# A change to a kernel

A Trainium2 kernel in raw Bass. Each change is traced through the code before it is run; then its result is given, and at the end why.

## The inputs

The reference program's inputs, by name, type and shape:

~~~text
x: float32 [32, 512, 512]
cond_1024: float32 [32, 512]
mask_BxS_bk0: bool [32, 512]
L0_cond_ada_w: float32 [512, 1536]
L0_cond_ada_b: float32 [1536]
L0_cond_ssm_w1: float32 [512, 512]
L0_cond_ssm_b1: float32 [512]
L0_cond_ssm_w2: float32 [512, 512]
L0_cond_ssm_b2: float32 [512]
L0_cond_bwd_w1: float32 [512, 512]
L0_cond_bwd_b1: float32 [512]
L0_cond_bwd_w2: float32 [512, 512]
L0_cond_bwd_b2: float32 [512]
L0_cond_ffada_w: float32 [512, 1536]
L0_cond_ffada_b: float32 [1536]
L0_cond_ff_w1: float32 [512, 1024]
L0_cond_ff_b1: float32 [1024]
L0_cond_ff_w2: float32 [1024, 512]
L0_cond_ff_b2: float32 [512]
~~~

## The kernel

This version passes the check below. Parts that the changes do not touch are left out, as marked.

~~~python
from contextlib import ExitStack
import concourse.bass as bass
from concourse import mybir
F32 = mybir.dt.float32
BF16 = mybir.dt.bfloat16
F32R = mybir.dt.float32r
U32 = mybir.dt.uint32
I32 = mybir.dt.int32
U8 = mybir.dt.uint8
ALU = mybir.AluOpType
ACT = mybir.ActivationFunctionType
AX = mybir.AxisListType
P = 128
EPS = 1e-6
DMA = 16
FREE = 1
def build(nc, x, cond, mask, ada_w, ada_b, ssm_w1, ssm_b1, ssm_w2, ssm_b2, bwd_w1, bwd_b1, bwd_w2, bwd_b2,
          ffada_w, ffada_b, ff_w1, ff_b1, ff_w2, ff_b2, out):
    B, S, D = x.shape
    T = B * S
    K = D // P
    J = S // P
    HID = ff_w1.shape[1]
    M = HID // P
# ... lines 25 to 27 left out
    assert HID == 2 * D and S == D and J == K and J * B == P == C and T < 1 << 23 and FEW < C // J
# ... lines 29 to 31 left out
    with ctx:
        def sb(name, shape, dt=F32):
            return ctx.enter_context(nc.sbuf_tensor(name, shape, dt))
        def sem(name):
            return ctx.enter_context(nc.semaphore(name))
        w1_hi = sb("w1_hi", [P, K, HID], F32R)
        w1_lo = sb("w1_lo", [P, K, HID], F32R)
        w2_hi = sb("w2_hi", [P, M, D], F32R)
        w2_lo = sb("w2_lo", [P, M, D], F32R)
# ... lines 41 to 44 left out
        full = sb("full", [P, 4, S])
        xhat = sb("xhat", [P, J, D])
        stage = sb("stage", [P, 3, K, D])
        stage_raw = stage[:, 0:2, :, :].rearrange("p c k d -> p (c k d)")
        region = sb("region", [P, 24, 512])
        xg = region[:, 0:4, :]
        tab_ln = region[:, 4:12, :].rearrange("p (j t) d -> p j (t d)", j=J)
        tab_out = region[:, 12:20, :].rearrange("p (j t) d -> p j (t d)", j=J)
        xr = region[:, 20:24, :]
        x_sb = [region[:, 0:4, :], region[:, 4:8, :]]
        gate_sb = [region[:, 8:10, :], region[:, 10:12, :]]
        o_sb = [region[:, 12:16, :], region[:, 16:20, :]]
# ... lines 57 to 65 stand in the diff
        before = halves[:, 0:P]
        totals_before = halves[:, P:2 * P]
        ident = sb("ident", [P, P])[:, :]
        upto = sb("upto", [P, P], BF16)
        ones = sb("ones", [P, P], BF16)
        mask_bf = sb("mask_bf", [P, C], BF16)
        totals = sb("totals", [P, P], BF16)
        total = sb("total", [P, 1])
        finder = sb("finder", [P, P])
# ... lines 75 to 80 left out
        mod_b = sb("mod_b", [P, B + 1, 2, K])
# ... lines 82 to 99 left out
        is_none = full[:, 1, 0:C]
        ps_o = [ctx.enter_context(nc.psum_tensor(f"ps_o{j}", [P, 512], F32)) for j in range(J)]
        ps_h = [ctx.enter_context(nc.psum_tensor(f"ps_h{i}", [P, 512], F32)) for i in range(2)]
        ps_x = [ctx.enter_context(nc.psum_tensor(f"ps_x{i}", [P, 512], F32)) for i in range(2)]
        compact = nc.dram_tensor("compact_rows", [T + S, D], F32).ap()
        table_ln = nc.dram_tensor("table_ln", [B, 2 * D], F32).ap()
        table_out = nc.dram_tensor("table_out", [B, 2 * D], F32).ap()
        table_b = nc.dram_tensor("table_b", [B, 2 * D], F32).ap()
        x_rows = x.rearrange("b s d -> (b s) d")
        x_tiles = x.rearrange("b (p j) d -> b p j d", j=J)
        out_tiles = out.rearrange("b (p j) d -> b p j d", j=J)
# ... lines 111 to 118 stand in the diff
        dve_step = sem("dve_step")
        mask_ready, totals_ps, totals_ready, ranks_ps = (
            sem("mask_ready"), sem("totals_ps"), sem("totals_ready"), sem("ranks_ps"))
# ... lines 122 to 129 stand in the diff
        class Pipe:
            def __init__(self, tag):
                self.stats_done = sem(f"{tag}_stats_done")
                self.mean_done = sem(f"{tag}_mean_done")
                self.var_ready = sem(f"{tag}_var_ready")
                self.rstd_ready = sem(f"{tag}_rstd_ready")
                self.xhat_ready = sem(f"{tag}_xhat_ready")
                self.x_turned = sem(f"{tag}_x_turned")
                self.y_hi_ready = sem(f"{tag}_y_hi_ready")
# ... lines 139 to 143 left out
                self.out_ready = sem(f"{tag}_out_ready")
# ... lines 145 to 149 left out
        a_stored, a_filled = sem("a_stored"), sem("a_filled")
# ... lines 151 to 159 left out
        def wait_alone(eng, semaphore, value):
            eng.wait_ge(semaphore, value)
            eng.sem_inc(waited, 1)
        def runs_of(eng):
            eng.wait_ge(runs_ready, 1)
            return eng.value_load(runs[0:1, 0:1], min_val=1, max_val=C // J - 1)
        @block.sync
        def _(sp):
            with nc.allow_non_contiguous_dma(reason="four mask bytes, single biases"):
                sp.dma_start(mask_u8[:, :].rearrange("p (b j) -> p b j", j=J),
# ... lines 170 to 184 stand in the diff
            raw = raw_w1.rearrange("p (k t) d -> p k t d", k=K)
            sp.dma_start(raw[:, :, 0, :], ssm_w1.rearrange("(k p) n -> p k n", p=P)).then_inc(raw_w1_in, DMA)
            sp.dma_start(raw[:, :, 1, :], bwd_w1.rearrange("(k p) n -> p k n", p=P)).then_inc(raw_w1_in, DMA)
            with nc.allow_non_contiguous_dma(reason="single biases"):
                sp.dma_start(b1_a[:, 0:HALF], ssm_b1.rearrange("(m p) -> p m", p=P)).then_inc(b1_in, DMA)
                sp.dma_start(b1_a[:, HALF:M], bwd_b1.rearrange("(m p) -> p m", p=P)).then_inc(b1_in, DMA)
# ... lines 191 to 209 stand in the diff
            fill_end = sp.value_load(runs[0:1, 1:2], min_val=FEW + 1, max_val=C // J + 1)
            with sp.Fori(end + 1, fill_end) as i:
                sp.dma_start(compact_blocks[bass.ds(i, 1)].rearrange("o p j d -> (o p) j d"), stage[:, 2, :, :]
                             ).then_inc(a_filled, DMA)
            def load_row(s, u):
                sp.dma_start(x_sb[u], x_tiles[bass.ds(s, 1)].rearrange("o p j d -> (o p) j d")
# ... lines 216 to 221 stand in the diff
            sp.wait_ge(a.xhat_ready, J * end + J)
            load_row(0, 0)
            load_row(1, 1)
            for c in range(2):
# ... lines 226 to 232 stand in the diff
                    sp.wait_ge(b.out_ready, J * s + J)
                    sp.dma_start(out_tiles[bass.ds(s, 1)].rearrange("o p j d -> (o p) j d"), o_sb[u]
                                 ).then_inc(b_stored[u], DMA)
                    load_row((s + 2) % B, u)
            for u in range(2):
                sp.wait_ge(b_stored[u], DMA * (B // 2) + FREE)
                sp.wait_ge(b_x_in[u], DMA * (B // 2 + 1))
                sp.wait_ge(b_gate_in[u], DMA * (B // 2 + 1))
        @block.gpsimd
        def _(pool):
            def count_up(to, pattern, base, per_partition):
                nc.gpsimd.iota(to, pattern=pattern, base=base, channel_multiplier=per_partition,
                               allow_small_or_imprecise_dtypes=True).then_inc(consts_set, 1)
            count_up(diff, [[1, P]], 0, -1)
            nc.gpsimd.memset(ident, 0.0).then_inc(zeros_set, 1)
# ... lines 248 to 252 left out
            nc.gpsimd.affine_select(out=ident, in_=ident, compare_op=ALU.not_equal, fill=1.0, base=0,
                                    pattern=[[-1, P]], channel_multiplier=1).then_inc(ident_ready, 1)
            def power(pipe, t):
                pool.wait_ge(pipe.var_ready, t + 1)
                nc.gpsimd.tensor_tensor(out=rstd[:, :], in0=var_eps[:, :], in1=minus_half[:, :],
                                        op=ALU.pow).then_inc(pipe.rstd_ready, 1)
            def gather(to, table, index, done):
                nc.gpsimd.indirect_dma_start(out=to, out_offset=None, in_=table,
                                             in_offset=bass.IndirectOffsetOnAxis(ap=index, axis=0)).then_inc(done, DMA)
            def gather_x(t):
                wait_alone(pool, a_idx_ln, t + 1)
                for j in range(J):
                    gather(xg[:, j, :], x_rows, idx_ln[:, 0, j:j + 1], a_x_in)
            def gather_modulation():
                for j in range(J):
                    gather(tab_ln[:, j, :], table_ln, idx_ln[:, 1, j:j + 1], a_tab_in)
            def gather_residual(i):
# ... lines 270 to 298 stand in the diff
                    nc.gpsimd.indirect_dma_start(
                        out=x_sb[u][:, j, :], out_offset=None, in_=compact[0:blocks * S, :],
# ... lines 301 to 310 stand in the diff
                with pool.Fori(0, B // 2) as i:
                    for u in range(2):
                        s = 2 * i + u
                        wait_alone(pool, b_idx_over, s + 2)
                        overlay(1 - u, i + 1 + u, blocks)
                        power(b, s + 1)
            with pool.If(end <= FEW - 1):
                overlay_rest(FEW)
            with pool.Else():
                overlay_rest(C // J)
        @block.scalar
        def _(act):
            act.wait_ge(cond_in, DMA)
            nc.scalar.activation(silu_sb, cond_sb, ACT.Silu).then_inc(silu_done, 1)
            def cut_w1(raw):
# ... lines 326 to 334 stand in the diff
                for m in range(M):
                    act.wait_ge(pipe.h_summed, M * s + m + 1)
                    if m >= 2:
                        act.wait_ge(pipe.h_lo_ready, M * s + m - 1)
                    nc.scalar.activation(full[:, m % 2, :], ps_h[m % 2][:, :], func, bias=b1[:, m:m + 1])
                    nc.scalar.activation(h_hi[:, m, :], ps_h[m % 2][:, :], func,
                                         bias=b1[:, m:m + 1]).then_inc(pipe.h_hi_ready, 1)
            def cut_input(pipe, t, u):
                for k in range(K):
                    act.wait_ge(pipe.x_turned, K * t + k + 1)
                    if k >= 2:
                        act.wait_ge(pipe.y_lo_ready, K * t + k - 1)
                    for to in (full[:, 2 + k % 2, :], y_hi[:, k, :]):
                        if u is None:
                            last = nc.scalar.activation(to, ps_x[k % 2][:, :], ACT.Copy)
                        else:
# ... lines 351 to 359 stand in the diff
                cut_hidden(a, i, b1_a, ACT.Gelu)
                cut_input(a, i + 1, None)
            cut_hidden(a, end, b1_a, ACT.Gelu)
            act.wait_ge(ff_w1_in, DMA)
            cut_w1(stage_raw)
# ... lines 365 to 372 stand in the diff
                    cut_hidden(b, s, b1_b, ACT.Gelu_apprx_tanh)
                    act.wait_ge(b_mod_cur, s + 2)
                    cut_input(b, s + 1, 1 - u)
        @block.vector
        def _(dve):
            steps = [0]
            def link(ins):
                steps[0] += 1
                ins.then_inc(dve_step, 1)
                dve.wait_ge(dve_step, steps[0])
            dve.sem_inc(gated, FREE)
# ... lines 384 to 389 left out
            dve.wait_ge(totals_ps, 1)
            link(nc.vector.tensor_copy(total[:, :], ps_x[1][:, 0:1]))
            nc.vector.tensor_scalar(totals[:, :], ones[:, :], total[:, 0:1], None, ALU.mult).then_inc(totals_ready, 1)
            nc.vector.tensor_scalar(totals_before, before, total[:, 0:1], None,
                                    ALU.mult).then_inc(totals_ready, 1)
            bits_j, bits_s = J.bit_length() - 1, S.bit_length() - 1
            link(nc.vector.tensor_copy(col_bits[:, 0:1], col_no[:, :]))
            nc.vector.tensor_scalar(col_bits[:, 1:2], col_bits[:, 0:1], bits_j, bits_s, ALU.logical_shift_right,
# ... lines 398 to 403 stand in the diff
            link(nc.vector.tensor_tensor(edges[:, 0:1], edges[:, 1:2], total[:, :], ALU.subtract))
            link(nc.vector.tensor_copy(finder[:, P - 1:P], col_bits[:, 0:1]))
            def own(ins, steps, count):
                ins.then_inc(steps, 1)
                wait_alone(dve, steps, count)
            def choose_columns(t, column_of, scratch):
                own(nc.vector.tensor_scalar(scratch, slot_no[:, :], edges[:, 1:2], None, ALU.is_lt),
                    slot_cols, 3 * t + 1)
                own(nc.vector.scalar_tensor_tensor(out=column_of, in0=slot_no[:, :], scalar=edges[:, 0:1],
                                                   in1=scratch, op0=ALU.is_ge, op1=ALU.mult), slot_cols, 3 * t + 2)
                own(nc.vector.tensor_scalar(edges[:, :], edges[:, :], -float(S), None, ALU.add),
                    slot_cols, 3 * t + 3)
            def find_tokens(t, ps, scratch):
# ... lines 417 to 422 left out
                own(nc.vector.tensor_reduce(place[:, :], upto_slot, AX.X, ALU.add), places_read, 4 * t + 2)
                tok = tok_no[:, bass.ds(J * t, J)]
                own(nc.vector.scalar_tensor_tensor(out=tok, in0=place[:, :], scalar=float(J),
                                                      in1=found[:, :, P - 1], op0=ALU.mult, op1=ALU.add), places_read, 4 * t + 3)
                nc.vector.tensor_scalar(slots[:, :], slots[:, :], float(S), None, ALU.add)
                own(nc.vector.tensor_scalar(row_no[:, bass.ds(J * t, J)], tok, bits_s, None,
                                               ALU.logical_shift_right), places_read, 4 * t + 4)
            def copy_numbers(to, t):
                nc.vector.tensor_copy(to[:, 0, :], tok_no[:, bass.ds(J * t, J)])
# ... lines 432 to 439 stand in the diff
            link(nc.vector.tensor_copy(runs_f[0:1, 0:1], ps_h[0][0:1, P:P + 1]))
            link(nc.vector.tensor_scalar(runs_f[0:1, 1:2], runs_f[0:1, 0:1], float(S + 1), float(S - 1),
                                         ALU.max, ALU.add))
            link(nc.vector.tensor_scalar(runs_f[0:1, 2:3], runs_f[0:1, 1:2], 1.0 / S, -(S - 1) / (2.0 * S) - 1.0,
                                         ALU.mult, ALU.add))
            link(nc.vector.tensor_copy(runs[0:1, 0:1], runs_f[0:1, 2:3]))
            link(nc.vector.tensor_copy(runs_f[0:1, 3:4], runs[0:1, 0:1]))
            link(nc.vector.tensor_scalar(runs_f[0:1, 4:5], runs_f[0:1, 3:4], float(FEW - 1), float(C // J - FEW),
                                         ALU.is_gt, ALU.mult))
            link(nc.vector.tensor_scalar(runs[0:1, 1:2], runs_f[0:1, 4:5], float(FEW + 1), None, ALU.add))
            link(nc.vector.tensor_scalar(runs_f[0:1, 5:6], runs_f[0:1, 3:4], -float(S), None, ALU.mult))
            link(nc.vector.tensor_tensor(runs_f[0:1, 5:6], runs_f[0:1, 5:6], runs_f[0:1, 0:1], ALU.add))
            link(nc.vector.tensor_scalar(runs[0:1, 3:4], runs_f[0:1, 5:6], 1.0, None, ALU.max))
            link(nc.vector.tensor_scalar(runs_f[0:1, 3:4], runs_f[0:1, 3:4], 1.0, None, ALU.add))
            nc.vector.tensor_tensor(runs[0:1, 2:3], runs[0:1, 1:2], runs_f[0:1, 3:4],
                                    ALU.subtract).then_inc(runs_ready, 1)
            link(nc.vector.tensor_scalar(is_none, mask_bf[:, :], -(NONE + 1.0), NONE, ALU.mult, ALU.add))
            link(nc.vector.tensor_tensor(over_no[:, 0:C], ps_h[1][:, 0:C], is_none, ALU.add))
            link(nc.vector.memset(over_no[:, C:C + J], int(NONE)))
            def statistics(pipe, t, tokens):
                for j in range(J):
                    nc.vector.bn_stats(stats[:, j, :], tokens[:, j, :]).then_inc(pipe.stats_done, 1)
                wait_alone(dve, pipe.stats_done, J * t + J)
                for j in range(J):
                    nc.vector.bn_aggr(mean_var[:, j, :], stats[:, j, :]).then_inc(pipe.mean_done, 1)
                dve.wait_ge(pipe.mean_done, J * t + J)
                nc.vector.tensor_scalar(var_eps[:, :], mean_var[:, :, 1], EPS, None, ALU.add).then_inc(pipe.var_ready, 1)
            def normal(j, tokens):
                return nc.vector.tensor_scalar(xhat[:, j, :], tokens[:, j, :], mean_var[:, j, 0:1], rstd[:, j:j + 1],
                                               ALU.subtract, ALU.mult)
            def low_input(pipe, t):
                for k in range(K):
                    dve.wait_ge(pipe.y_hi_ready, K * t + k + 1)
                    nc.vector.tensor_tensor(y_lo[:, k, :], full[:, 2 + k % 2, :], y_hi[:, k, :].bitcast(F32),
                                            ALU.subtract).then_inc(pipe.y_lo_ready, 1)
            def low_hidden(pipe, s, between):
                for m in range(M):
                    dve.wait_ge(pipe.h_hi_ready, M * s + m + 1)
                    nc.vector.tensor_tensor(h_lo[:, m, :], full[:, m % 2, :], h_hi[:, m, :].bitcast(F32),
                                            ALU.subtract).then_inc(pipe.h_lo_ready, 1)
                    between(m)
            def low_w1(raw, chunks):
                for k in range(K):
# ... lines 483 to 493 stand in the diff
                    dve.wait_ge(a_scaled, 2 * J * t + j + 1)
                    nc.vector.tensor_tensor(xhat[:, j, :], xhat[:, j, :], tab_ln[:, j, 0:D],
                                            ALU.mult).then_inc(a_scaled, 1)
                for j in range(J):
                    dve.wait_ge(a_scaled, 2 * J * t + J + j + 1)
                    nc.vector.tensor_tensor(xhat[:, j, :], xhat[:, j, :], tab_ln[:, j, D:2 * D],
                                            ALU.add).then_inc(a.xhat_ready, 1)
            def statistics_a(t):
                dve.wait_ge(a_x_in, J * DMA * t + J * DMA)
                statistics(a, t, xg)
            def normal_a(t):
# ... lines 505 to 539 stand in the diff
                dve.wait_ge(a_res_in, 2 * J * DMA * i + 2 * J * DMA)
                for j in range(J):
                    nc.vector.tensor_tensor(xr[:, j, :], xr[:, j, :], tab_out[:, j, D:2 * D],
                                            ALU.add).then_inc(a_biased, 1)
                dve.wait_ge(a.o_summed, i + 1)
                for j in range(J):
                    nc.vector.tensor_tensor(tab_out[:, j, 0:D], ps_o[j][:, :], tab_out[:, j, 0:D],
                                            ALU.mult).then_inc(gated, 1)
                for j in range(J):
                    dve.wait_ge(gated, J * i + j + 1 + FREE)
                    dve.wait_ge(a_biased, J * i + j + 1)
                    nc.vector.tensor_tensor(xr[:, j, :], xr[:, j, :], tab_out[:, j, 0:D],
                                            ALU.add).then_inc(a.out_ready, 1)
            end = runs_of(dve)
            with dve.Fori(0, end) as i:
                copy_numbers(idx_out, i).then_inc(a_idx_out, 1)
                def between(m):
                    if m == 1:
                        find_tokens(i + 2, ps_x[0][:, :], full[:, 3, :])
# ... lines 559 to 565 left out
                low_input(a, i + 1)
                wait_alone(dve, a.y_lo_ready, K * i + 2 * K)
                choose_columns(i + 3, full[:, 2, :], full[:, 3, :])
                new_rows(i)
            def copy_current(t, u):
                nc.vector.tensor_copy(idx_over[:, :], over_no[:, bass.ds(J * t, J)]).then_inc(b_idx_over, 1)
                nc.vector.tensor_copy(mod_cur[:, u, :, :], mod_b[:, bass.ds(t, 1), :, :].rearrange(
# ... lines 573 to 581 left out
            def add_bias(u):
                for j in range(J):
                    nc.vector.tensor_tensor(x_sb[u][:, j, :], x_sb[u][:, j, :], gate_sb[u][:, 1, :],
                                            ALU.add).then_inc(b_based, 1)
            copy_numbers(idx_out, end).then_inc(a_idx_out, 1)
# ... lines 587 to 592 left out
            low_hidden(a, end, between)
            low_w1(stage_raw, K)
            low_input(b, 0)
            new_rows(end)
            add_bias(0)
            low_w2(2)
            with dve.Fori(0, B // 2) as i:
                for u in range(2):
# ... lines 601 to 609 left out
                    low_input(b, s + 1)
                    dve.wait_ge(b_stored[u], DMA * i + FREE)
                    dve.wait_ge(b.o_summed, s + 1)
                    for j in range(J):
                        nc.vector.tensor_tensor(o_sb[u][:, j, :], ps_o[j][:, :], gate_sb[u][:, 0, :],
                                                ALU.mult).then_inc(gated, 1)
                    for j in range(J):
                        dve.wait_ge(gated, J * s + J * end + J + j + 1 + FREE)
                        nc.vector.tensor_tensor(o_sb[u][:, j, :], o_sb[u][:, j, :], x_sb[u][:, j, :],
                                                ALU.add).then_inc(b.out_ready, 1)
        @block.tensor
        def _(pe):
# ... lines 622 to 625 left out
            for k in range(K):
                last = nc.tensor.transpose(ps_o[3][:, B * k:B * k + B], silu_sb[:, P * k:P * k + P], ident[0:B, 0:B])
            last.then_inc(cond_turned, 1)
            pe.wait_ge(totals_ready, 2)
            nc.tensor.matmul(ps_h[0][:, 0:P], mask_bf[:, :], upto[:, :], start=True, stop=False)
            nc.tensor.matmul(ps_h[0][:, 0:P], before, totals[:, :], start=False, stop=True)
            nc.tensor.matmul(ps_h[0][0:1, P:P + 1], totals[:, 0:1], ones[:, 0:1], start=True, stop=True)
            nc.tensor.matmul(ps_h[1][:, 0:C], upto[:, :], mask_bf[:, :], start=True, stop=False)
            nc.tensor.matmul(ps_h[1][:, 0:C], ones[:, :], totals_before, start=False, stop=True
                             ).then_inc(ranks_ps, 1)
            def look_up(t, ps, column_of):
                pe.wait_ge(slot_cols, 3 * t + 2)
                for j in range(J):
                    last = nc.tensor.matmul(ps[:, P * j:P * j + P], column_of[:, P * j:P * j + P], finder[:, :],
                                            start=True, stop=True)
# ... lines 641 to 668 stand in the diff
                if k >= 2:
                    pe.wait_ge(pipe.y_hi_ready, K * t + k - 1)
                for j in range(J):
                    last = nc.tensor.transpose(ps_x[k % 2][:, P * j:P * j + P], xhat[:, j, P * k:P * k + P], ident)
                last.then_inc(pipe.x_turned, 1)
            def layer1(pipe, s, chunks, width, between):
                for m in range(M):
                    if m >= 2:
                        pe.wait_ge(pipe.h_hi_ready, M * s + m - 1)
                    for k in range(K):
                        if m == 0:
                            pe.wait_ge(pipe.y_hi_ready, K * s + k + 1)
                            pe.wait_ge(pipe.y_lo_ready, K * s + k + 1)
                            pe.wait_ge(w1_hi_ready, chunks + k + 1)
                            pe.wait_ge(w1_lo_ready, chunks + k + 1)
                        w_hi, w_lo = w1_hi[:, k, P * m:P * m + P], w1_lo[:, k, P * m:P * m + P]
                        to, hi, lo = ps_h[m % 2][:, 0:width], y_hi[:, k, 0:width], y_lo[:, k, 0:width]
                        nc.tensor.matmul(to, w_hi, hi, start=(k == 0), stop=False)
                        nc.tensor.matmul(to, w_hi, lo, start=False, stop=False)
# ... lines 688 to 698 stand in the diff
                        hi, lo = h_hi[:, m, P * j:P * j + P], h_lo[:, m, P * j:P * j + P]
                        nc.tensor.matmul(ps_o[j][:, :], hi, w2_hi[:, m, :], start=(m == 0), stop=False)
                        nc.tensor.matmul(ps_o[j][:, :], hi, w2_lo[:, m, :], start=False, stop=False)
                        last = nc.tensor.matmul(ps_o[j][:, :], lo, w2_hi[:, m, :], start=False, stop=(m == M - 1))
                    if m == M - 1:
# ... lines 704 to 713 stand in the diff
                def between(m):
                    if m == 0:
                        look_up(i + 2, ps_x[0], full[:, 2, :])
                def turn(k):
                    if k == 0:
# ... lines 719 to 728 stand in the diff
                last_supertile(S, J)
            with pe.Fori(0, B // 2) as i:
                for u in range(2):
                    s = 2 * i + u
                    layer1(b, s, K, S, lambda m: None)
                    layer2(b, s, J * s + J * end + J + FREE, 2, J, lambda k: turn_chunk(b, s + 1, k))
_INS = ['x', 'cond_1024', 'mask_BxS_bk0', 'L0_cond_ada_w', 'L0_cond_ada_b', 'L0_cond_ssm_w1', 'L0_cond_ssm_b1',
        'L0_cond_ssm_w2', 'L0_cond_ssm_b2', 'L0_cond_bwd_w1', 'L0_cond_bwd_b1', 'L0_cond_bwd_w2', 'L0_cond_bwd_b2',
        'L0_cond_ffada_w', 'L0_cond_ffada_b', 'L0_cond_ff_w1', 'L0_cond_ff_b1', 'L0_cond_ff_w2', 'L0_cond_ff_b2']
# ... lines 738 to 753 left out
~~~

## The check

Each version is built for the chip and then run in the instruction-level simulator with its race detector on. The run must end, and the outputs must be finite and agree with the reference within bounds. A version can fail by a data race, a semaphore race, a deadlock, NaN or inf, wrong values, a read of memory that it has not written, or a refusal by the build. The simulator fills memory that was never written with NaN and refuses most reads of bytes that still belong to an earlier tile.

## Change 1, to the kernel above

~~~diff
--- before.py
+++ after.py
@@ -57,9 +57,11 @@
         cond_sb = region[0:B, 4, :]
         silu_sb = region[0:B, 5, :]
         b2_bwd = region[0:B, 6, :]
-        rows_a = region[0:B, 8:12, :]
+        rows_ln = region[0:B, 8:10, :]
+        rows_out = full[0:B, 2:4, :]
         raw_w1 = region[:, 12:20, :]
         rows_b = region[0:B, 20:22, :]
+        shift_scale_b = full[0:B, 0:2, :]
         siluT = region[:, 22, 0:K * B].rearrange("p (k b) -> p k b", k=K)
         diff = region[:, 23, 0:P]
         halves = region[:, 23, P:3 * P].bitcast(BF16)
@@ -111,8 +113,8 @@
         compact_blocks = compact.rearrange("(i j p) d -> i p j d", p=P, j=J)
         mask_in, cond_in, bias_in, b1_in = sem("mask_in"), sem("cond_in"), sem("bias_in"), sem("b1_in")
         ada_in = [sem(f"ada_in{i}") for i in range(6)]
-        raw_w1_in, raw_w2_in = sem("raw_w1_in"), sem("raw_w2_in")
-        ff_w1_in, ff_w2_in = sem("ff_w1_in"), sem("ff_w2_in")
+        raw_w1_in, raw_w2_in = sem("raw_w1_in"), [sem("raw_w2_in0"), sem("raw_w2_in1")]
+        ff_w1_in, ff_w2_in = sem("ff_w1_in"), [sem("ff_w2_in0"), sem("ff_w2_in1")]
         consts_set, zeros_set, ident_ready = sem("consts_set"), sem("zeros_set"), sem("ident_ready")
         silu_done, cond_turned, siluT_ready = sem("silu_done"), sem("cond_turned"), sem("siluT_ready")
         ada_done = sem("ada_done")
@@ -122,8 +124,8 @@
         slot_cols, places_ps, places_read = sem("slot_cols"), sem("places_ps"), sem("places_read")
         runs_ready = sem("runs_ready")
         rows_a_ready, rows_b_ready = sem("rows_a_ready"), sem("rows_b_ready")
-        tables_a_out, table_b_out = sem("tables_a_out"), sem("table_b_out")
-        mod_ready = sem("mod_ready")
+        table_ln_out, table_out_out, table_b_out = sem("table_ln_out"), sem("table_out_out"), sem("table_b_out")
+        mod_turned, mod_ready = sem("mod_turned"), sem("mod_ready")
         w1_hi_ready, w1_lo_ready = sem("w1_hi_ready"), sem("w1_lo_ready")
         w2_hi_ready, w2_lo_ready = sem("w2_hi_ready"), sem("w2_lo_ready")
         gated = sem("gated")
@@ -170,15 +172,16 @@
                              mask.rearrange("b (p j) -> p b j", j=J)).then_inc(mask_in, DMA)
             for u in range(2):
                 sp.sem_inc(b_stored[u], FREE)
+            sp.sem_inc(a_stored, FREE)
             sp.dma_start(cond_sb, cond).then_inc(cond_in, DMA)
             for c in range(3):
                 sp.dma_start(stage[:, c, :, :], thirds(ada_w)[c]).then_inc(ada_in[c], DMA)
             def to_rows(vec):
                 return vec.rearrange("(o w d) -> o w d", o=1, d=D).to_broadcast([B, vec.shape[0] // D, D])
-            sp.dma_start(rows_a[:, 0:1, :], to_rows(ada_b[D:2 * D])).then_inc(bias_in, DMA)
-            sp.dma_start(rows_a[:, 1:2, :], to_rows(ada_b[0:D])).then_inc(bias_in, DMA)
-            sp.dma_start(rows_a[:, 2:3, :], to_rows(ada_b[2 * D:3 * D])).then_inc(bias_in, DMA)
-            sp.dma_start(rows_a[:, 3:4, :], to_rows(ssm_b2)).then_inc(bias_in, DMA)
+            sp.dma_start(rows_ln[:, 0:1, :], to_rows(ada_b[D:2 * D])).then_inc(bias_in, DMA)
+            sp.dma_start(rows_ln[:, 1:2, :], to_rows(ada_b[0:D])).then_inc(bias_in, DMA)
+            sp.dma_start(rows_out[:, 0:1, :], to_rows(ada_b[2 * D:3 * D])).then_inc(bias_in, DMA)
+            sp.dma_start(rows_out[:, 1:2, :], to_rows(ssm_b2)).then_inc(bias_in, DMA)
             sp.dma_start(b2_bwd.rearrange("p (o d) -> p o d", o=1), to_rows(bwd_b2)).then_inc(bias_in, DMA)
             sp.dma_start(rows_b[:, 0:1, :], to_rows(ffada_b[2 * D:3 * D])).then_inc(bias_in, DMA)
             sp.dma_start(rows_b[:, 1:2, :], to_rows(ff_b2)).then_inc(bias_in, DMA)
@@ -191,19 +194,23 @@
                 sp.dma_start(b1_b[:, :], ff_b1.rearrange("(m p) -> p m", p=P)).then_inc(b1_in, DMA)
                 sp.dma_start(mod_bias[:, :, :], ffada_b[0:2 * D].rearrange("(t k p) -> p t k", p=P, k=K)
                              ).then_inc(b1_in, DMA)
-            for c in range(3):
+            def load_ffada(c):
                 sp.wait_ge(ada_done, c + 1)
                 sp.dma_start(stage[:, c, :, :], thirds(ffada_w)[c]).then_inc(ada_in[3 + c], DMA)
+            load_ffada(0)
+            load_ffada(1)
             sp.wait_ge(rows_a_ready, 1)
-            sp.dma_start(table_ln.rearrange("b (t d) -> b t d", t=2), rows_a[:, 0:2, :]).then_inc(tables_a_out, DMA)
-            sp.dma_start(table_out.rearrange("b (t d) -> b t d", t=2), rows_a[:, 2:4, :]).then_inc(tables_a_out, DMA)
+            sp.dma_start(table_ln.rearrange("b (t d) -> b t d", t=2), rows_ln).then_inc(table_ln_out, DMA)
+            load_ffada(2)
+            sp.wait_ge(rows_a_ready, 2)
+            sp.dma_start(table_out.rearrange("b (t d) -> b t d", t=2), rows_out).then_inc(table_out_out, DMA)
             for c, w2 in enumerate((ssm_w2, bwd_w2)):
                 sp.wait_ge(ada_done, 4 + c)
-                sp.dma_start(stage[:, c, :, :], w2.rearrange("(m p) n -> p m n", p=P)).then_inc(raw_w2_in, DMA)
-            sp.wait_ge(rows_b_ready, 1)
+                sp.dma_start(stage[:, c, :, :], w2.rearrange("(m p) n -> p m n", p=P)).then_inc(raw_w2_in[c], DMA)
+            sp.wait_ge(rows_b_ready, 3)
             sp.dma_start(table_b.rearrange("b (t d) -> b t d", t=2), rows_b).then_inc(table_b_out, DMA)
-            sp.wait_ge(w2_hi_ready, 1)
-            sp.wait_ge(w2_lo_ready, 1)
+            sp.wait_ge(w2_hi_ready, 2)
+            sp.wait_ge(w2_lo_ready, 2)
             sp.dma_start(stage_raw.rearrange("p (k n) -> p k n", k=K),
                          ff_w1.rearrange("(k p) n -> p k n", p=P)).then_inc(ff_w1_in, DMA)
             end = runs_of(sp)
@@ -216,6 +223,12 @@
                              ).then_inc(b_x_in[u], DMA)
                 sp.dma_start(gate_sb[u], table_b[bass.ds(s, 1), :].rearrange("o (t d) -> o t d", t=2)
                              .to_broadcast([P, 2, D])).then_inc(b_gate_in[u], DMA)
+            def store_new(i):
+                sp.wait_ge(a.out_ready, J * i + J)
+                sp.dma_start(compact_blocks[bass.ds(i, 1)].rearrange("o p j d -> (o p) j d"), xr
+                             ).then_inc(a_stored, DMA)
+            with sp.Fori(0, end) as i:
+                store_new(i)
             sp.wait_ge(table_b_out, DMA)
             sp.wait_ge(a_x_in, J * DMA * end + 2 * J * DMA)
             sp.wait_ge(a_tab_in, J * DMA * end + 2 * J * DMA)
@@ -226,7 +239,8 @@
                 sp.wait_ge(w1_hi_ready, K + (c + 1) * K // 2)
                 sp.wait_ge(w1_lo_ready, K + (c + 1) * K // 2)
                 sp.dma_start(stage[:, c, :, :], ff_w2.rearrange("(c m p) n -> c p m n", c=2, p=P)[c]
-                             ).then_inc(ff_w2_in, DMA)
+                             ).then_inc(ff_w2_in[c], DMA)
+            store_new(end)
             with sp.Fori(0, B // 2) as i:
                 for u in range(2):
                     s = 2 * i + u
@@ -270,29 +284,25 @@
                 wait_alone(pool, a_idx_out, i + 1)
                 for j in range(J):
                     gather(tab_out[:, j, :], table_out, idx_out[:, 1, j:j + 1], a_res_in)
+                wait_alone(pool, a_stored, DMA * i + FREE)
                 for j in range(J):
                     gather(xr[:, j, :], x_rows, idx_out[:, 0, j:j + 1], a_res_in)
-            def store_new(i):
-                wait_alone(pool, a.out_ready, J * i + J)
-                pool.dma_start(compact_blocks[bass.ds(i, 1)].rearrange("o p j d -> (o p) j d"), xr
-                               ).then_inc(a_stored, DMA)
-                wait_alone(pool, a_stored, DMA * i + DMA)
             gather_x(0)
             power(a, 0)
-            pool.wait_ge(tables_a_out, 2 * DMA)
+            pool.wait_ge(table_ln_out, DMA)
             gather_modulation()
             gather_x(1)
             gather_modulation()
             pool.wait_ge(w1_hi_ready, K)
             pool.wait_ge(w1_lo_ready, K)
+            pool.wait_ge(table_out_out, DMA)
             pool.wait_ge(table_b_out, DMA)
             end = runs_of(pool)
             with pool.Fori(0, end) as i:
+                power(a, i + 1)
                 gather_residual(i)
-                power(a, i + 1)
                 gather_x(i + 2)
                 gather_modulation()
-                store_new(i)
             def overlay(u, loads, blocks):
                 wait_alone(pool, b_x_in[u], DMA * loads)
                 for j in range(J):
@@ -301,10 +311,11 @@
                         in_offset=bass.IndirectOffsetOnAxis(ap=idx_over[:, j:j + 1], axis=0),
                         bounds_check=blocks * S - 1, oob_is_err=False).then_inc(b_over_in, DMA)
             wait_alone(pool, b_idx_over, 1)
+            pool.wait_ge(a_stored, DMA + FREE)
             overlay(0, 1, 1)
             power(b, 0)
             gather_residual(end)
-            store_new(end)
+            wait_alone(pool, a_stored, DMA * end + DMA + FREE)
             fills = pool.value_load(runs[0:1, 2:3], min_val=1, max_val=C // J)
             wait_alone(pool, a_filled, DMA * fills)
             def overlay_rest(blocks):
@@ -326,9 +337,12 @@
                 for k in range(K):
                     nc.scalar.activation(w1_hi[:, k, :], raw[:, k * HID:(k + 1) * HID], ACT.Copy
                                          ).then_inc(w1_hi_ready, 1)
-            def cut_w2():
-                nc.scalar.activation(w2_hi[:, :, :].rearrange("p k n -> p (k n)"), stage_raw, ACT.Copy
-                                     ).then_inc(w2_hi_ready, 1)
+            def cut_w2(raw_in):
+                for c in range(2):
+                    act.wait_ge(raw_in[c], DMA)
+                    nc.scalar.activation(w2_hi[:, K * c:K * c + K, :].rearrange("p k n -> p (k n)"),
+                                         stage[:, c, :, :].rearrange("p k n -> p (k n)"), ACT.Copy
+                                         ).then_inc(w2_hi_ready, 1)
             act.wait_ge(raw_w1_in, 2 * DMA)
             cut_w1(raw_w1.rearrange("p t d -> p (t d)"))
             def cut_hidden(pipe, s, b1, func):
@@ -351,9 +365,9 @@
                             last = nc.scalar.activation(to, ps_x[k % 2][:, :], ACT.Identity,
                                                         scale=mod_cur[:, u, 0, k:k + 1], bias=mod_cur[:, u, 1, k:k + 1])
                     last.then_inc(pipe.y_hi_ready, 1)
+            act.wait_ge(table_out_out, DMA)
             cut_input(a, 0, None)
-            act.wait_ge(raw_w2_in, 2 * DMA)
-            cut_w2()
+            cut_w2(raw_w2_in)
             act.wait_ge(b1_in, 4 * DMA)
             end = runs_of(act)
             with act.Fori(0, end) as i:
@@ -365,8 +379,7 @@
             act.wait_ge(b_mod_cur, 1)
             cut_input(b, 0, 0)
             act.wait_ge(a.o_summed, end + 1)
-            act.wait_ge(ff_w2_in, 2 * DMA)
-            cut_w2()
+            cut_w2(ff_w2_in)
             with act.Fori(0, B // 2) as i:
                 for u in range(2):
                     s = 2 * i + u
@@ -398,6 +411,8 @@
                                     ALU.logical_shift_left)
             link(nc.vector.tensor_scalar(col_bits[:, 2:3], col_bits[:, 0:1], J - 1, None, ALU.bitwise_and))
             link(nc.vector.tensor_tensor(col_bits[:, 0:1], col_bits[:, 1:2], col_bits[:, 2:3], ALU.bitwise_or))
+            dve.wait_ge(cond_turned, 1)
+            nc.vector.tensor_copy(siluT, ps_o[3][:, 0:K * B].rearrange("p (k b) -> p k b", k=K)).then_inc(siluT_ready, 1)
             dve.wait_ge(ranks_ps, 1)
             nc.vector.tensor_copy(finder[:, 0:P - 1], ps_h[0][:, 0:P - 1])
             link(nc.vector.tensor_copy(edges[:, 1:2], ps_h[0][:, P - 1:P]))
@@ -432,8 +447,6 @@
                 return nc.vector.tensor_copy(to[:, 1, :], row_no[:, bass.ds(J * t, J)])
             choose_columns(0, xhat[:, 0, :], xhat[:, 1, :])
             choose_columns(1, xhat[:, 2, :], xhat[:, 3, :])
-            dve.wait_ge(cond_turned, 1)
-            nc.vector.tensor_copy(siluT, ps_o[3][:, 0:K * B].rearrange("p (k b) -> p k b", k=K)).then_inc(siluT_ready, 1)
             find_tokens(0, ps_x[0][:, :], xhat[:, 1, :])
             copy_numbers(idx_ln, 0).then_inc(a_idx_ln, 1)
             find_tokens(1, ps_x[1][:, :], xhat[:, 3, :])
@@ -483,11 +496,14 @@
                     dve.wait_ge(w1_hi_ready, chunks + k + 1)
                     nc.vector.tensor_tensor(w1_lo[:, k, :], raw[:, k * HID:(k + 1) * HID],
                                             w1_hi[:, k, :].bitcast(F32), ALU.subtract).then_inc(w1_lo_ready, 1)
-            def low_w2(times):
-                dve.wait_ge(w2_hi_ready, times)
-                nc.vector.tensor_tensor(w2_lo[:, :, :].rearrange("p k n -> p (k n)"), stage_raw,
-                                        w2_hi[:, :, :].rearrange("p k n -> p (k n)").bitcast(F32),
-                                        ALU.subtract).then_inc(w2_lo_ready, 1)
+            def low_w2(halves):
+                for c in range(2):
+                    dve.wait_ge(w2_hi_ready, halves + c + 1)
+                    to = slice(K * c, K * c + K)
+                    nc.vector.tensor_tensor(w2_lo[:, to, :].rearrange("p k n -> p (k n)"),
+                                            stage[:, c, :, :].rearrange("p k n -> p (k n)"),
+                                            w2_hi[:, to, :].rearrange("p k n -> p (k n)").bitcast(F32),
+                                            ALU.subtract).then_inc(w2_lo_ready, 1)
             def modulate_a(t):
                 dve.wait_ge(a_tab_in, J * DMA * t + J * DMA)
                 for j in range(J):
@@ -505,35 +521,42 @@
                 dve.wait_ge(a.rstd_ready, t + 1)
                 for j in range(J):
                     normal(j, xg).then_inc(a_scaled, 1)
+            dve.wait_ge(bias_in, 7 * DMA)
+            link(nc.vector.tensor_tensor(rows_out[:, 1, :], rows_out[:, 1, :], b2_bwd, ALU.add))
+            dve.wait_ge(ada_done, 1)
+            link(nc.vector.tensor_tensor(rows_ln[:, 1, :], ps_o[0][0:B, :], rows_ln[:, 1, :], ALU.add))
+            link(nc.vector.tensor_scalar(rows_ln[:, 0, :], rows_ln[:, 0, :], 1.0, None, ALU.add))
+            dve.wait_ge(ada_done, 2)
+            nc.vector.tensor_tensor(rows_ln[:, 0, :], ps_o[1][0:B, :], rows_ln[:, 0, :], ALU.add
+                                    ).then_inc(rows_a_ready, 1)
+            dve.wait_ge(ada_done, 3)
+            link(nc.vector.tensor_tensor(rows_out[:, 0, :], ps_o[2][0:B, :], rows_out[:, 0, :], ALU.add))
+            nc.vector.tensor_tensor(rows_out[:, 1, :], rows_out[:, 0, :], rows_out[:, 1, :], ALU.mult
+                                    ).then_inc(rows_a_ready, 1)
             statistics_a(0)
-            dve.wait_ge(bias_in, 7 * DMA)
-            link(nc.vector.tensor_tensor(rows_a[:, 3, :], rows_a[:, 3, :], b2_bwd, ALU.add))
-            for c, to in enumerate((1, 0, 2)):
-                dve.wait_ge(ada_done, c + 1)
-                link(nc.vector.tensor_tensor(rows_a[:, to, :], ps_o[c][0:B, :], rows_a[:, to, :], ALU.add))
-            nc.vector.tensor_scalar(rows_a[:, 0, :], rows_a[:, 0, :], 1.0, None, ALU.add)
-            nc.vector.tensor_tensor(rows_a[:, 3, :], rows_a[:, 2, :], rows_a[:, 3, :], ALU.mult
-                                    ).then_inc(rows_a_ready, 1)
             normal_a(0)
             low_w1(raw_w1.rearrange("p t d -> p (t d)"), 0)
+            for c in range(2):
+                dve.wait_ge(ada_done, 4 + c)
+                nc.vector.tensor_copy(shift_scale_b[:, c, :], ps_o[c][0:B, :]).then_inc(rows_b_ready, 1)
             modulate_a(0)
             copy_numbers(idx_ln, 1).then_inc(a_idx_ln, 1)
+            low_input(a, 0)
             dve.wait_ge(b1_in, 4 * DMA)
             link(nc.vector.memset(mod_b[:, B, :, :], 0.0))
             link(nc.vector.tensor_scalar(mod_bias[:, 1, :], mod_bias[:, 1, :], 1.0, None, ALU.add))
-            dve.wait_ge(ada_done, 5)
+            dve.wait_ge(mod_turned, 1)
             for c, to in enumerate((1, 0)):
                 last = nc.vector.tensor_tensor(
                     mod_b[:, 0:B, to, :],
-                    ps_h[0][:, c * K * B:(c + 1) * K * B].rearrange("p (k b) -> p b k", k=K),
+                    ps_o[3][:, c * K * B:(c + 1) * K * B].rearrange("p (k b) -> p b k", k=K),
                     mod_bias[:, c:c + 1, :].to_broadcast([P, B, K]), ALU.add)
             last.then_inc(mod_ready, 1)
             dve.wait_ge(ada_done, 6)
             link(nc.vector.tensor_tensor(rows_b[:, 0, :], ps_o[2][0:B, :], rows_b[:, 0, :], ALU.add))
             nc.vector.tensor_tensor(rows_b[:, 1, :], rows_b[:, 0, :], rows_b[:, 1, :], ALU.mult
                                     ).then_inc(rows_b_ready, 1)
-            low_input(a, 0)
-            low_w2(1)
+            low_w2(0)
             wait_alone(dve, a.y_lo_ready, K)
             choose_columns(2, full[:, 2, :], full[:, 3, :])
             def new_rows(i):
@@ -641,28 +664,18 @@
                 last.then_inc(places_ps, 1)
             look_up(0, ps_x[0], xhat[:, 0, :])
             look_up(1, ps_x[1], xhat[:, 2, :])
+            def modulation(first):
+                for c in range(3):
+                    pe.wait_ge(ada_in[first + c], DMA)
+                    if first:
+                        pe.wait_ge(rows_a_ready, 1 + c // 2)
+                    for k in range(K):
+                        last = nc.tensor.matmul(ps_o[c][0:B, :], siluT[:, k, :], stage[:, c, k, :],
+                                                start=(k == 0), stop=(k == K - 1))
+                    last.then_inc(ada_done, 1)
             pe.wait_ge(siluT_ready, 1)
-            for c in range(3):
-                pe.wait_ge(ada_in[c], DMA)
-                for k in range(K):
-                    last = nc.tensor.matmul(ps_o[c][0:B, :], siluT[:, k, :], stage[:, c, k, :],
-                                            start=(k == 0), stop=(k == K - 1))
-                last.then_inc(ada_done, 1)
-            pe.wait_ge(rows_a_ready, 1)
-            pe.wait_ge(runs_ready, 1)
-            for c in range(2):
-                pe.wait_ge(ada_in[3 + c], DMA)
-                for f in range(K):
-                    for k in range(K):
-                        last = nc.tensor.matmul(ps_h[0][:, (c * K + f) * B:(c * K + f + 1) * B],
-                                                stage[:, c, k, P * f:P * f + P], siluT[:, k, :],
-                                                start=(k == 0), stop=(k == K - 1))
-                last.then_inc(ada_done, 1)
-            pe.wait_ge(ada_in[5], DMA)
-            for k in range(K):
-                last = nc.tensor.matmul(ps_o[2][0:B, :], siluT[:, k, :], stage[:, 2, k, :],
-                                        start=(k == 0), stop=(k == K - 1))
-            last.then_inc(ada_done, 1)
+            modulation(0)
+            modulation(3)
             def turn_chunk(pipe, t, k):
                 if k == 0:
                     pe.wait_ge(pipe.xhat_ready, J * t + J)
@@ -688,11 +701,12 @@
                         last = nc.tensor.matmul(to, w_lo, hi, start=False, stop=(k == K - 1))
                     last.then_inc(pipe.h_summed, 1)
                     between(m)
-            def layer2(pipe, s, free, weights, subs, turn):
-                pe.wait_ge(w2_hi_ready, weights)
-                pe.wait_ge(w2_lo_ready, weights)
+            def layer2(pipe, s, free, halves, subs, turn):
                 pe.wait_ge(gated, free)
                 for m in range(M):
+                    if m % K == 0:
+                        pe.wait_ge(w2_hi_ready, halves + m // K + 1)
+                        pe.wait_ge(w2_lo_ready, halves + m // K + 1)
                     pe.wait_ge(pipe.h_hi_ready, M * s + m + 1)
                     pe.wait_ge(pipe.h_lo_ready, M * s + m + 1)
                     for j in range(subs):
@@ -704,10 +718,16 @@
                         last.then_inc(pipe.o_summed, 1)
                     if m in TURN_AFTER:
                         turn(TURN_AFTER.index(m))
+            for c in range(2):
+                pe.wait_ge(rows_b_ready, c + 1)
+                for k in range(K):
+                    last = nc.tensor.transpose(ps_o[3][:, (c * K + k) * B:(c * K + k + 1) * B],
+                                               shift_scale_b[:, c, P * k:P * k + P], ident[0:B, 0:B])
+            last.then_inc(mod_turned, 1)
             for k in range(K):
                 turn_chunk(a, 0, k)
             pe.wait_ge(mod_ready, 1)
-            pe.wait_ge(rows_b_ready, 1)
+            pe.wait_ge(rows_b_ready, 3)
             end = runs_of(pe)
             last_tokens = pe.value_load(runs[0:1, 3:4], min_val=1, max_val=S)
             with pe.Fori(0, end) as i:
@@ -719,10 +739,10 @@
                         pe.wait_ge(places_read, 4 * i + 12)
                     turn_chunk(a, i + 1, k)
                 layer1(a, i, 0, S, between)
-                layer2(a, i, J * i + FREE, 1, J, turn)
+                layer2(a, i, J * i + FREE, 0, J, turn)
             def last_supertile(width, subs):
                 layer1(a, end, 0, width, lambda m: None)
-                layer2(a, end, J * end + FREE, 1, subs, lambda k: turn_chunk(b, 0, k))
+                layer2(a, end, J * end + FREE, 0, subs, lambda k: turn_chunk(b, 0, k))
             with pe.If(last_tokens <= P):
                 last_supertile(2 * P, 1)
             with pe.Else():
~~~

### Trace

1. Hunks in order.
 - Names: `rows_a` (region 8:12) becomes `rows_ln` (region 8:10) and `rows_out` (full 2:4); new `shift_scale_b` (full 0:2).
 - Semaphores: two each for `raw_w2_in` and `ff_w2_in`; `table_ln_out`, `table_out_out`, `mod_turned`.
 - sync: `a_stored` gets FREE; ffada loads interleave with table stores; w2 waits are counted in halves; `store_new` moves here from gpsimd.
 - gpsimd: `power(a, i + 1)` comes first in the loop; an `a_stored` wait precedes the xr gathers.
 - scalar: `cut_w2` in halves; `table_out_out` wait.
 - vector: siluT copy earlier; rows, halves and low_input reordered.
 - tensor: `modulation(0)`, `modulation(3)`, transposes into ps_o[3], layer2 waits by half.

2. Shapes. `S == D`, J = K and J*B = 128 with 512-wide tiles give J = K = 4, B = 32, HID = 1024, M = 8. `rows_out` is [32, 2, 512] on partitions 0-31. The transposes fill ps_o[3] columns (c*4+k)*32, up to 256 of 512. Each is a [32,128] input with a 32x32 identity, legal and inside one bank. The old read formula `c * K * B` with (k b) matches, and c=0 still goes to slot 1 (shift).

3. Does full 2:4 clash? The bias DMAs write it at the start; printed early scratch is in `xhat`, and `is_none` is full slot 1. After DVE's own adds and multiply on `rows_out`, the next writer is ACT in `cut_input(a, 0, None)`, behind `act.wait_ge(table_out_out, DMA)`, which follows the store that reads the rows. Lines that might alias `full` elsewhere are left out. No clash is printed.

4. Does full 0:2 clash? DVE writes it after the linked `over_no` add has read `is_none`. PE reads it after `rows_b_ready` 1 and 2. ACT's first later write is in cut_hidden, after `h_summed`; PE reaches layer1 only after `mod_ready`, which needs `mod_turned`. The chain is complete.

5. PSUM reuse by modulation(3). c=0 writes ps_o[0] after rows_a_ready 1; DVE increments that on the ps_o[1] add, after the linked ps_o[0] read. c=1 waits 1 as well, and that read is the very instruction that increments. c=2 waits 1 + 2//2 = 2, on the multiply after the linked ps_o[2] read. ps_o[3]: the siluT copy is complete at `siluT_ready`, before the transposes. layer2 rewrites ps_o[0..3] after mod_ready and rows_b_ready 3. While DVE reads ps_o[0] at ada_done 4, PE works on ps_o[1] or ps_o[2], other banks. Removing the early `runs_ready` wait on PE is harmless: modulation no longer touches ps_h, and layer1 needs xhat, which DVE makes after reading both ps_h banks.

6. Does DVE wait on something it blocks itself? The siluT copy needs `cond_turned`, issued by PE before `totals_ready`. The rows need ada_done 1, 2, 3 from modulation(0), with loads already issued. The copies need ada_done 4 and 5: SP issues load_ffada(0) and (1) at ada_done 1 and 2. Then low_input(a, 0) needs ACT, which needs x_turned (PE after rows_b_ready 2 and xhat_ready 4) and `table_out_out` (rows_a_ready 2, past). `mod_turned` and ada_done 6 come from earlier PE work. low_w2(0) needs raw_w2_in[0] and [1], issued at ada_done 4 and 5. No cycle here.

7. Region overlays. gather_modulation writes region 4:12 after `table_ln_out`. By then rows_a_ready 1 means b2_bwd (linked) was read and silu was transposed. xr (20:24) covers rows_b and siluT; pool waits `table_b_out`, which needs rows_b_ready 3 and so ada_done 6. The store reads rows_b before that increment. tab_out covers raw_w1, guarded by both w1 waits at K. Then table_out itself: pool now waits `table_out_out`, so the first residual gather reads written rows.

8. w2 halves. `cut_w2` writes m 0..3 from stage 0 and 4..7 from stage 1, so w2_hi_ready is 1, 2, then 3, 4. low_w2(0) waits 1, 2; low_w2(2) waits 3, 4. layer2 waits at m=0 and m=4 for halves+1 and halves+2, in b 3 and 4. SP overwrites stage_raw with ff_w1 only at 2 and 2. The second cut follows `a.o_summed` end+1. ff_w2 half c lands after w1 chunks K+2 and K+4; each stage slot holds 2048 columns, two w1 chunks.

9. Store loop. First trip: a_stored = 1; pool waits 16*0+1 and gathers xr; DVE reaches out_ready 4; SP stores; a_stored = 17. Trip 1: pool waits 17 before xr. Last: gather_residual(end) waits 16*end+1. Can another store fill a count? Store i+1 needs out_ready from gathers that waited for store i, so one is in flight at a time. The DMA page of the Trainium skill warns about two DMAs in flight on one semaphore; that does not arise.

10. The removed wait on out_ready also protected tab_out: gather i+1 now overwrites it after only `a_idx_out` i+2. Could the last add of new_rows(i) still read it? copy_numbers(idx_out, i+1) is issued on DVE after those adds. Here only reads need to have ended, and ScalarE/VectorE queues are strict FIFO. At i = end, `copy_numbers(idx_out, end)` also follows new_rows. An overwrite of idx_out during a gather is excluded by the a_res_in wait at 2*J*DMA*(i+1).

11. power(a, i+1) before the residual: it needs var_ready i+2 from DVE's statistics, whose xg was gathered one trip earlier (before the loop for i=0). DVE needs the residual only in new_rows(i), at the end of the trip. The exact place of statistics_a is left out, but calls before new_rows fit the printed order. rstd is rewritten after var_ready, which follows the earlier normals. This closes.

12. Tail. SP's `load_row` waits are unchanged. The overlay of block 0 waits a_stored 17, reached since end >= 1. store_new(end) comes after w1_lo_ready 2K, which DVE gives before new_rows(end), so SP does not block DVE. The later overlays wait for 16*end+17, all stores landed. The `FREE` increment precedes all stores in SP order, the pattern of `b_stored`.

13. Forecast: no printed fault. The riskiest access is the tab_out gather overtaking DVE's final add, closed by `copy_numbers(idx_out, i).then_inc(a_idx_out, 1)` behind it on the FIFO queue. The residual risk is in left-out aliases of `full`.

Verdict before the run: it passes the check (chance of passing: 83 in 100).

### Result

The version passed the check.

## Why change 1 passed

A near version failed with a semaphore race:

~~~text
SemaphoreRace: Activation (I-602) waits for semaphore $111 raw_w2_in >= 16, which can be met by SP (I-84) (incremented it to 16) and also by SP (I-86) (incremented it to 32): on hardware the wait may pass after either.
~~~

From that version to this one:

~~~diff
--- before.py
+++ after.py
@@ -114,6 +114,6 @@
         mask_in, cond_in, bias_in, b1_in = sem("mask_in"), sem("cond_in"), sem("bias_in"), sem("b1_in")
         ada_in = [sem(f"ada_in{i}") for i in range(6)]
-        raw_w1_in, raw_w2_in = sem("raw_w1_in"), sem("raw_w2_in")
-        ff_w1_in, ff_w2_in = sem("ff_w1_in"), sem("ff_w2_in")
+        raw_w1_in, raw_w2_in = sem("raw_w1_in"), [sem("raw_w2_in0"), sem("raw_w2_in1")]
+        ff_w1_in, ff_w2_in = sem("ff_w1_in"), [sem("ff_w2_in0"), sem("ff_w2_in1")]
         consts_set, zeros_set, ident_ready = sem("consts_set"), sem("zeros_set"), sem("ident_ready")
         silu_done, cond_turned, siluT_ready = sem("silu_done"), sem("cond_turned"), sem("siluT_ready")
@@ -207,5 +207,5 @@
             for c, w2 in enumerate((ssm_w2, bwd_w2)):
                 sp.wait_ge(ada_done, 4 + c)
-                sp.dma_start(stage[:, c, :, :], w2.rearrange("(m p) n -> p m n", p=P)).then_inc(raw_w2_in, DMA)
+                sp.dma_start(stage[:, c, :, :], w2.rearrange("(m p) n -> p m n", p=P)).then_inc(raw_w2_in[c], DMA)
             sp.wait_ge(rows_b_ready, 3)
             sp.dma_start(table_b.rearrange("b (t d) -> b t d", t=2), rows_b).then_inc(table_b_out, DMA)
@@ -240,5 +240,5 @@
                 sp.wait_ge(w1_lo_ready, K + (c + 1) * K // 2)
                 sp.dma_start(stage[:, c, :, :], ff_w2.rearrange("(c m p) n -> c p m n", c=2, p=P)[c]
-                             ).then_inc(ff_w2_in, DMA)
+                             ).then_inc(ff_w2_in[c], DMA)
             store_new(end)
             with sp.Fori(0, B // 2) as i:
@@ -340,5 +340,5 @@
             def cut_w2(raw_in):
                 for c in range(2):
-                    act.wait_ge(raw_in, (c + 1) * DMA)
+                    act.wait_ge(raw_in[c], DMA)
                     nc.scalar.activation(w2_hi[:, K * c:K * c + K, :].rearrange("p k n -> p (k n)"),
                                          stage[:, c, :, :].rearrange("p k n -> p (k n)"), ACT.Copy
~~~

The place that could most easily break is the split of `cut_w2`. ACT now starts on half 0 while the load of half 1 may be in flight. SP issues the two w2 loads after `ada_done` 4 and 5, with no wait for the first load to land.

In the near version both loads incremented one `raw_w2_in`, and ACT waited for `(c + 1) * DMA`. The message says that the wait for 16 can be met by I-84 (to 16) and by I-86 (to 32). These are likely the loads of `stage[:, 0]` and `stage[:, 1]`.

The rule is in the message, and the Trainium skill's DMA page gives the mechanism. A DMA adds its 16 in parts as its engines finish, so early parts of a second DMA can complete a count before the first has landed. ACT could then cut a half that is not all there.

Here `.then_inc(raw_w2_in[c], DMA)` and `act.wait_ge(raw_in[c], DMA)` give each half its own semaphore, and 16 can come only from its own load. `ff_w2_in[c]` does the same for the second set. The kernel before the change used one semaphore safely, because ACT waited for `2 * DMA`, the sum of both loads. `a_stored` stays a single semaphore, since one store is in flight at a time.

On a chip. No chip run of this version is shown, and a pass in the simulator leaves that open.

The trace in hindsight. The forecast was right, but the deciding risk was only partly closed. Step 8 counts `w2_hi_ready` and `w2_lo_ready` and does not ask which load can meet ACT's wait for a half. Step 9 applies the rule on two DMAs in flight to `a_stored` only.

Step 10 is false in "after only `a_idx_out` i+2". In trip i+1 the pool first runs `power(a, i + 2)`, which waits for `var_ready` at i+3, and only then the residual gather.

Step 11 rests on the unprinted place of `statistics_a`, and step 3 on unprinted aliases of `full`. The pass settles both for the simulator's check.

To carry over. When a wait for the sum of several DMAs is split so that work starts after each one, check that two loads in flight do not share the semaphore, since a partial count can be met by the later load.
